# A change to a kernel

A Trainium2 kernel in raw Bass. Each change is traced through the code before it is run; then its result is given, and at the end why.

## The inputs

The reference program's inputs, by name, type and shape:

~~~text
dense_ctx: float32 [2048, 16]
ids: int32 [2048, 8]
tbl_0: float32 [1250, 1024]
tbl_1: float32 [1000, 1024]
tbl_2: float32 [1250, 1024]
tbl_3: float32 [12500, 1024]
tbl_4: float32 [1000, 1024]
tbl_5: float32 [1250, 1024]
tbl_6: float32 [12500, 1024]
tbl_7: float32 [1250, 1024]
W_top1: float32 [1040, 512]
b_top1: float32 [512]
W_top2: float32 [512, 256]
b_top2: float32 [256]
W_top3: float32 [256, 1]
L0_rec_Wn1: float32 [1024, 1024]
L0_rec_bn1: float32 [1024]
L0_rec_Wn2: float32 [1024, 1024]
L0_rec_bn2: float32 [1024]
L0_rec_Wa1: float32 [2048, 1024]
L0_rec_ba1: float32 [1024]
L0_rec_Wa2: float32 [1024, 1024]
L0_rec_ba2: float32 [1024]
L0_rec_Wo1: float32 [2048, 1024]
L0_rec_bo1: float32 [1024]
L0_rec_Wo2: float32 [1024, 1024]
L0_rec_bo2: float32 [1024]
L0_rec_not_idx: int32 [2]
L0_rec_and_pairs: int32 [2, 2]
L0_rec_or_pairs: int32 [1, 2]
~~~

## The kernel

This version passes the check below. Parts that the changes do not touch are left out, as marked.

~~~python
from contextlib import ExitStack
import numpy as np
import concourse.bass as bass
from concourse import mybir
B, F, H = 2048, 8, 1024
D, M1, M2 = 16, 512, 256
TABLE_ROWS = [1250, 1000, 1250, 12500, 1000, 1250, 12500, 1250]
TABLE_START = [sum(TABLE_ROWS[:f]) for f in range(F)]
ALL_ROWS = sum(TABLE_ROWS)
NOTS, AND_PAIRS, OR_PAIRS = 2, 2, 1
P = 128
KT = H // P
MT1, MT2 = M1 // P, M2 // P
BLOCK = 512
BLOCKS = B // BLOCK
RT = BLOCK // P
TILES = B // P
# ... lines 18 to 21 left out
C_PT = C_PX + SLOTS
# ... lines 23 to 30 stand in the diff
S_W3 = S_T2 + MT2
S_COLS = S_W3 + MT2
RING = 4
G_FOLD = 2 * KT
G_NOT = NOTS * 2 * KT
G_AND = AND_PAIRS * KT + MT1
G_OR = KT + 2 * MT1
G0_NOT = G_FOLD
G0_AND = G0_NOT + BLOCKS * G_NOT
G0_OR = G0_AND + BLOCKS * G_AND
R_NOT, R_AND, R_OR = NOTS * RT, 2 * AND_PAIRS * RT, 3 * RT
R0_NOT = RT
R0_AND = R0_NOT + BLOCKS * R_NOT + 2 * RT
R0_OR = R0_AND + BLOCKS * R_AND
T_OR = MT1 + MT2 + 1
T_STORES = 16 * (1 + BLOCKS * NOTS * RT // 2)
# ... lines 47 to 54 left out
U_N1, U_N2, U_FA, U_FO, U_WT, U_X, U_H, U_ALL, U_RA, U_RO, U_REM, U_JOB = 0, 1, 2, 3, 4, 5, 7, 9, 10, 11, 12, 13
# ... lines 56 to 59 left out
def build(nc, table, ids, fields, consts, smalls, bn2, wn1, wn2, pair_w, w2ta, w2to, wt1, wt1d,
          wt2, dense_t, out):
    fp32, fp16, i32 = mybir.dt.float32, mybir.dt.float16, mybir.dt.int32
    ALU, ACT, AX = mybir.AluOpType, mybir.ActivationFunctionType, mybir.AxisListType
    MAX = bass.bass_isa.ReduceOp.max
    ctx = ExitStack()
    with ctx:
        def sb(name, shape, dt=fp32):
            return ctx.enter_context(nc.sbuf_tensor(name, shape, dt))
        def sem(name):
            return ctx.enter_context(nc.semaphore(name))
        def dram(name, shape, dt=fp32):
            return nc.dram_tensor(name, shape, dt, kind="Internal").ap()
        t_rows = dram("t_rows", (NOTS * B, H))
        and_dram = dram("and_dram", (BLOCKS * P, MT1 * BLOCK))
        pair_split = dram("pair_split", (PAIR_SLICES, P, 2 * SLICE), fp16)
# ... lines 76 to 82 stand in the diff
        Fw = sb("Fw", [P, 2 * KT * M1], fp16)
        Wt = sb("Wt", [P, 2 * KT * M1], fp16)
        rows = sb("rows", [P, 2, H])
        acc = sb("acc", [P, MT1, BLOCK])
        tmp = sb("tmp", [P, 2, BLOCK])
        side = sb("side", [P, 2, BLOCK])
        cst = sb("cst", [P, K_COLS])
# ... lines 90 to 93 left out
        rem_w = sb("rem_w", [P, F + NOTS])
# ... lines 95 to 99 left out
        up = sb("up", [P, 16])
# ... lines 101 to 103 left out
        slice_max = sb("slice_max", [P, PAIR_SLICES])
        slice_down = sb("slice_down", [P, PAIR_SLICES])
        u_pair = sb("u_pair", [P, PAIR_SLICES])
# ... lines 107 to 113 stand in the diff
        Ts = Wt[:, :].rearrange("p (s h n) -> p s h n", s=KT // 2, h=2)
# ... lines 115 to 120 left out
        not_rows = as_rows(2).rearrange("p (s n) -> p s n", n=H)
        first_rows = [as_rows(3 - n // RT)[:, n % RT * H:(n % RT + 1) * H] for n in range(2 * RT)]
        job_in_f = as_rows(3)[:, 0:SLICE]
        job_out = as_rows(3)[:, SLICE:2 * SLICE].bitcast(fp16).rearrange("p (h n) -> p h n", h=2)
# ... lines 125 to 133 stand in the diff
        seen = [rows[:, 1, :], side_row]
# ... lines 135 to 141 stand in the diff
        fold_in = [sem(f"fold_in{s}") for s in range(RING)]
# ... lines 143 to 147 left out
        t_stored = [sem(f"t_stored{s}") for s in range(2)]
# ... lines 149 to 152 left out
        sp_holds = sem("sp_holds")
# ... lines 154 to 159 left out
        not_in = [sem(f"not_in{s}") for s in range(RT)]
# ... lines 161 to 163 left out
        row_in = [sem(f"row_in{s}") for s in range(2)]
        first_in = [sem(f"first_in{n}") for n in range(2 * RT)]
        wt_out, wt_back = sem("wt_out"), sem("wt_back")
        rem_stored = [sem(f"rem_stored{s}") for s in range(2)]
        rem_in, rem_t_in = sem("rem_in"), [sem(f"rem_t_in{j}") for j in range(NOTS)]
        rem_step, rem_summed = sem("rem_step"), sem("rem_summed")
        mm_full = sem("mm_full")
        act_freed = sem("act_freed")
        dve_freed = sem("dve_freed")
# ... lines 173 to 181 stand in the diff
        acc_step = sem("acc_step")
# ... lines 183 to 188 stand in the diff
                         fields.partition_broadcast(P)).then_inc(ints_in, 16)
            sp.dma_start(small[:, :], smalls).then_inc(smalls_in, 16)
            sp.dma_start(T32, wt1.rearrange("p (k n) -> p k n", k=KT)).then_inc(wt_in, 16)
            for n in range(G_FOLD):
                if n >= RING:
                    sp.wait_ge(mm_full, n - RING + 1)
                w = w2ta if n < KT else w2to
                sp.dma_start(fold_w[:, n % RING, :, :].rearrange("p k m -> p (k m)"), w[n % KT]).then_inc(fold_in[n % RING], 16)
                if n == 1:
                    sp.dma_start(W[:, 0:KT * 2 * H].bitcast(fp32), wn1).then_inc(wn1_in, 16)
                if n == RING:
# ... lines 200 to 206 stand in the diff
            sp.wait_ge(lo_done, IN_WT + KT // 2)
            sp.dma_start(wt_split, Wt[:, :]).then_inc(wt_out, 16)
            def job_load(i, c):
                sp.wait_ge(job_lo, i * 4 + (c + 1))
                sp.dma_start(job_in_f, pair_w[bass.ds(i * 4 + c, 1), :, :].rearrange("a p n -> (a p) n")).then_inc(job_read, 16)
# ... lines 212 to 215 left out
            def rem_store(i, t):
                sp.wait_ge(seen_done, i * SEEN + (1 + (t + 1) * F))
                sp.dma_start(rem_rows[bass.ds(i * BLOCK + t * P, P), :], rem_acc[:, t % 2, :]).then_inc(rem_stored[t % 2], 16)
            with sp.Fori(0, BLOCKS) as i:
                for j in range(NOTS):
                    job_load(i, 2 * j)
# ... lines 222 to 227 stand in the diff
                            job_store(i, 2 * j + 1)
                        g = G0_NOT + j * 2 * KT + KT + 2 * bt + 1
                        sp.wait_ge(act_freed, i * G_NOT + (g + 1))
                        sp.dma_start(t_rows[bass.ds(i * BLOCK + (j * B + bt * P), P), :],
                                     t_out[:, bt % 2, :]).then_inc(t_stored[bt % 2], 16)
                    rem_store(i, 2 * j + 1)
# ... lines 234 to 260 stand in the diff
                sp.wait_ge(tl_full, i * T_OR + 1)
                sp.wait_ge(y_out, i * 16 + 16)
# ... lines 263 to 273 stand in the diff
                pool.wait_ge(what, value)
                pool.sem_inc(pool_holds, 1)
# ... lines 276 to 278 left out
            def pair_row(tile, slot, buf, n, i=None, per=0):
                gather(rows[:, buf, :], table, ALL_ROWS - 1,
                       stage[:, tile // RT, tile % RT, C_PX + slot:C_PX + slot + 1]).then_inc(x_in[buf], 16)
# ... lines 282 to 296 left out
            with pool.Fori(0, BLOCKS) as i:
# ... lines 298 to 300 left out
                pool.tensor_copy(stage[:, 0, :, :], idx[:, bass.ds(i * RT, RT), :]).then_inc(staged, 1)
                pool.tensor_copy(stage[:, 1, :, :], idx[:, bass.ds(i * RT + RT, RT), :]).then_inc(staged, 1)
                hold(staged, i * 2 + 2)
                for j in range(NOTS):
                    asked = 5 + 3 * j
                    if j == 0:
                        hold(lo_done, IN_WT + KT // 2)
# ... lines 308 to 314 stand in the diff
                            if k == at:
# ... lines 316 to 320 left out
                        else:
                            hold(seen_done, i * SEEN + n)
                        gather(seen[n % 2], table, ALL_ROWS - 1,
                               stage[:, 0, t, C_ALL + f:C_ALL + f + 1]).then_inc(seen_in[n % 2], 16)
# ... lines 325 to 331 stand in the diff
                first_table(n)
            over_partitions(X_ALL, 1, 5 + 3 * NOTS * BLOCKS + 1)
            for s in range(2):
                hold(t_stored[s], T_STORES)
            for n in range(2 * RT):
                hold(first_in[n], 16)
                gather(first_rows[n], t_rows, NOTS * B - 1,
                       idx[:, n % RT, C_PT + n // RT:C_PT + n // RT + 1]).then_inc(first_in[n], 16)
# ... lines 340 to 351 stand in the diff
            used = BLOCKS * R_AND // 2
            with pool.Fori(0, BLOCKS) as i:
                for s in range(2):
                    hold(row_in[s], i * (16 * RT) + 16 * used)
                pool.tensor_copy(stage[:, 0, :, :], idx[:, bass.ds(i * RT, RT), :]).then_inc(staged, 1)
# ... lines 357 to 376 stand in the diff
                    if second_half and q == len(pairs) // 2:
                        second_half()
                    for pa, pb in ((0, 0), (0, 1), (1, 0)):
                        last = pe.matmul(bank, a(pa), b(pb), start=(n == 0), stop=(n == 3 * len(pairs) - 1))
                        n += 1
                return last
            for n in range(G_FOLD):
# ... lines 384 to 386 left out
                for k in range(KT):
                    last = pe.matmul(mm[:, n % RING, :], fold_w[:, n % RING, k, :], T32[:, k, :],
                                     start=(k == 0), stop=(k == KT - 1))
                last.then_inc(mm_full, 1)
            pe.wait_ge(bvec_ready, 1)
            for m in range(MT1):
                for k in range(KT):
                    last = pe.matmul(tl[:, 0, m:m + 1], T32[:, k, m * P:(m + 1) * P], bvec[:, k:k + 1],
# ... lines 395 to 407 stand in the diff
                        g = G0_NOT + j * 2 * KT + m
                        pe.wait_ge(act_freed, i * G_NOT + (g - RING + 1))
                        products(mm[:, g % RING, :],
                                 [(lambda h, k=k: W_not[:, m, h, k * P:(k + 1) * P],
                                   lambda h, k=k: X[:, j, h, k, :]) for k in range(KT)]).then_inc(mm_full, 1)
# ... lines 413 to 420 stand in the diff
                            g = G0_NOT + j * 2 * KT + KT + 2 * bt + nh
                            pe.wait_ge(act_freed, i * G_NOT + (g - RING + 1))
                            products(mm[:, g % RING, :],
                                     [(lambda h, k=k: Hb[:, h, k, bt * P:(bt + 1) * P],
                                       lambda h, k=k: W_not[:, KT + k, h, nh * HALF:(nh + 1) * HALF])
                                      for k in range(KT)]).then_inc(mm_full, 1)
            def pair_group(bank, m, s0, second_half=None):
                return products(mm[:, bank, :],
                                [(lambda h, k=k: W_pair[:, m, h, k * P:(k + 1) * P],
                                  lambda h, k=k: X[:, s0 + k // KT, h, k % KT, :]) for k in range(2 * KT)],
                                second_half)
            def top_group(bank, m, weights, x):
# ... lines 433 to 465 stand in the diff
                        pe.wait_ge(dve_freed, i * (2 * MT1) + (MT1 + m + 1))
# ... lines 467 to 477 stand in the diff
                pe.wait_ge(wt_back, 16)
                for m in range(MT1):
                    for q, (weights, x) in enumerate(((Ts, X[:, 2, :, :, :]), (Fs, Hb))):
# ... lines 481 to 487 left out
                        top_group(n % RING, m, weights, x).then_inc(mm_full, 1)
                        if q:
# ... lines 490 to 497 stand in the diff
                    for k in range(MT1):
                        last = pe.matmul(tl[:, m % 2, :], wt2s[:, k, m * P:(m + 1) * P], acc[:, k, :],
                                         start=(k == 0), stop=(k == MT1 - 1))
                    last.then_inc(tl_full, 1)
                pe.wait_ge(tl_freed, i * T_OR + (MT1 + MT2 + 1))
                for k in range(MT2):
                    last = pe.matmul(tl[0:1, 0, :], small[:, S_W3 + k:S_W3 + k + 1], tmp[:, k, :],
                                     start=(k == 0), stop=(k == MT2 - 1))
                last.then_inc(tl_full, 1)
# ... lines 507 to 518 stand in the diff
                A(dst, mm[:, n % RING, :], ACT.Copy).then_inc(act_freed, 1)
            def split_in_place(n, hi, whole, scale, ready):
# ... lines 521 to 523 left out
                A(copied[n % 2], whole, ACT.Copy).then_inc(copy_done, 1)
                act.wait_ge(copy_done, n + 1)
                A(hi, copied[n % 2], ACT.Copy, scale=up[:, scale:scale + 1]).then_inc(hi_done, 1)
            def slice_of(n):
# ... lines 528 to 530 left out
                src, c, base, ready = ((Fs, U_FA, IN_FA, 3) if n < IN_FO else
# ... lines 532 to 534 left out
            def split(n):
                hi, whole, scale, ready = slice_of(n)
# ... lines 537 to 543 left out
            for n in range(RING):
                split(IN_FA + n)
# ... lines 546 to 557 stand in the diff
                A(job_out[:, 0, :], job_in_f, ACT.Copy,
                  scale=up[:, U_JOB + c % 2:U_JOB + c % 2 + 1]).then_inc(job_hi, 1)
            with act.Fori(0, BLOCKS) as i:
                for j in range(NOTS):
                    for m in range(KT):
                        g = G0_NOT + j * 2 * KT + m
                        act.wait_ge(mm_full, i * G_NOT + (g + 1))
                        act.wait_ge(h_split, i * (NOTS * KT) + max(j * KT + m, 1))
                        for dst in (Hb[:, 0, m, :], tmp[:, m % 2, :]):
                            last = A(dst, mm[:, g % RING, :], ACT.Relu, bias=b_not[:, j, m:m + 1],
                                     scale=u[:, V_NOT1 + j:V_NOT1 + j + 1])
                        last.then_inc(act_freed, 1)
                        if m == 4:
# ... lines 571 to 595 stand in the diff
                        for dst in dsts:
# ... lines 597 to 604 stand in the diff
                    act.wait_ge(mm_full, i * G_AND + (g + 1))
                    A(acc[:, m, :], mm[:, g % RING, :], ACT.Copy,
                      scale=u[:, V_TOPA:V_TOPA + 1]).then_inc(act_freed, 1)
# ... lines 608 to 613 stand in the diff
            with act.Fori(0, BLOCKS) as i:
                for m in range(KT):
                    act.wait_ge(mm_full, i * G_OR + (G0_OR + m + 1))
# ... lines 617 to 619 left out
                    for dst in (Hb[:, 0, m, :], tmp[:, m % 2, :]):
                        last = A(dst, mm[:, m % RING, :], ACT.Relu, bias=b_pair[:, 1, m:m + 1],
# ... lines 622 to 631 stand in the diff
                    act.wait_ge(tl_full, i * T_OR + (1 + MT1 + m + 1))
                    A(tmp[:, m, :], tl[:, m % 2, :], ACT.Relu,
                      bias=small[:, S_T2 + m:S_T2 + m + 1]).then_inc(tl_freed, 1)
                act.wait_ge(tl_full, i * T_OR + (1 + T_OR))
                A(acc[0:1, 0, :], tl[0:1, 0, :], ACT.Copy).then_inc(y_ready, 1)
                act.wait_ge(y_ready, i + 2)
                act.sem_inc(tl_freed, 1)
        @block.vector
        def _(dve):
# ... lines 641 to 740 left out
            def col(t, c):
                return t[:, c:c + 1]
# ... lines 743 to 805 left out
            scale_from(U_FA, col(all_max, X_FA))
# ... lines 807 to 821 stand in the diff
            dve.wait_ge(max_known, 5)
            scale_from(U_FO, col(all_max, X_FO))
# ... lines 824 to 830 stand in the diff
                                   in1=small[:, S_T1:S_T1 + MT1], op0=ALU.mult, op1=ALU.add).then_inc(c1_ready, 1)
# ... lines 832 to 835 left out
            dve.wait_ge(wt_out, 16)
            def hidden_lo(m, count, i, per):
                dve.wait_ge(act_freed, i * per + count)
                V.tensor_tensor(Hb[:, 1, m, :], tmp[:, m % 2, :], Hb[:, 0, m, :], ALU.subtract).then_inc(h_split, 1)
# ... lines 840 to 854 left out
            with dve.Fori(0, BLOCKS) as i:
                for j in range(NOTS):
# ... lines 857 to 874 left out
                    for m in range(KT):
# ... lines 876 to 882 left out
                        if m in (0, 1, 3, 6):
                            t = (0, 1, 3, 6).index(m)
                            dve.wait_ge(not_in[t], i * (16 * NOTS) + 16 * (j + 2))
# ... lines 886 to 891 left out
                            slot_scales(1 - j, i, PER)
# ... lines 893 to 899 stand in the diff
                            g = G0_NOT + j * 2 * KT + KT + 2 * bt + nh
                            dve.wait_ge(mm_full, i * G_NOT + (g + 1))
# ... lines 902 to 907 stand in the diff
                        if bt == 1:
                            job_scale(2 * j + 1)
                        if bt:
# ... lines 911 to 918 left out
            dve.sem_inc(max_asked, 1)
            dve.wait_ge(max_known, 5 + 3 * NOTS * BLOCKS + 1)
            x_all = col(all_max, X_ALL)
# ... lines 922 to 928 stand in the diff
                step(V.tensor_scalar(bound, bound, x_all, float(2 * H), ALU.mult, ALU.mult))
                step(V.tensor_tensor(bound, bound, col(all_max, bias), ALU.add))
                step(V.tensor_scalar(bound, bound, float(pairs_n), None, ALU.mult))
# ... lines 932 to 937 left out
            for dst, a, b in ((V_TOPA, U_RA, U_FA), (V_TOPO, U_RO, U_FO), (V_TOPR, U_REM, U_WT)):
                step(V.tensor_tensor(col(u, dst), col(down, a), col(down, b), ALU.mult))
            dve.sem_inc(scaled, 1)
            with dve.Fori(0, BLOCKS) as i:
# ... lines 942 to 947 stand in the diff
                            t, p0 = tmp[:, m % 2, :], 3 * m
                            dve.wait_ge(act_freed, i * G_AND + (g + 1))
                            V.tensor_tensor(t, t, Hb[:, 0, m, :], ALU.add).then_inc(pair_step, 1)
                            dve.wait_ge(pair_step, i * (3 * KT) + (p0 + 1))
                            V.tensor_tensor(t, t, Hb[:, 1, m, :], ALU.add).then_inc(pair_step, 1)
                            dve.wait_ge(pair_step, i * (3 * KT) + (p0 + 2))
# ... lines 954 to 975 stand in the diff
                        n = 2 * m + q
                        dve.wait_ge(mm_full, i * G_OR + (G0_OR + KT + n + 1))
                        V.scalar_tensor_tensor(out=acc[:, m, :], in0=mm[:, n % RING, :], scalar=col(u, c),
                                               in1=acc[:, m, :], op0=ALU.mult, op1=ALU.add).then_inc(acc_step, 1)
# ... lines 980 to 993 stand in the diff
def by_partition(w):
    k, n = w.shape
    return np.ascontiguousarray(w.reshape(k // P, P, n).transpose(1, 0, 2)).reshape(P, k // P * n)
def kernel(**inputs):
    import concourse.bacc as bacc
    from concourse.bass_utils import run_bass_kernel_spmd
    a = {k: np.asarray(v) for k, v in inputs.items()}
    consts = np.zeros((P, K_COLS), np.float32)
    consts[:, K_FIELD:K_FIELD + F] = np.arange(F)
# ... lines 1003 to 1009 stand in the diff
# ... lines 1010 to 1035 left out
~~~

## The check

Each version is built for the chip and then run in the instruction-level simulator with its race detector on. The run must end, and the outputs must be finite and agree with the reference within bounds. A version can fail by a data race, a semaphore race, a deadlock, NaN or inf, wrong values, a read of memory that it has not written, or a refusal by the build. The simulator fills memory that was never written with NaN and refuses most reads of bytes that still belong to an earlier tile. The race detector takes semaphore waits and drains, with what follows from them, as order. Queue order serves between TensorE's matmuls and transposes, except in the row-tile case below; on another engine it does not order a compute instruction's write after an earlier compute instruction's read, whatever the distance. It also counts as data races, when nothing orders them, two engines on one PSUM bank and 32-partition quadrant, reads included; two matmuls from different row tiles of one tiling mode into one bank and quadrant; and two Pool instructions in which different Q7 cores both read or both write the same 16 partitions, the cores being counted from each operand's start partition. A wait on an engine's compute instruction covers its earlier compute instructions. Most reads of SBUF or PSUM bytes last written under another tensor's name are refused, padding included.

## Change 1, to the kernel above

~~~diff
--- before.py
+++ after.py
@@ -23,8 +23,8 @@
 C_ALL = C_PT + SLOTS
 COLS = C_ALL + F
 SKIP = 1 << 20
-K_FIELD, K_START, K_LAST, K_ROW, K_IDENT = 0, F, 2 * F, 3 * F, 3 * F + TILES
-K_COLS = K_IDENT + P
+K_FIELD, K_START, K_LAST, K_ROW = 0, F, 2 * F, 3 * F
+K_COLS = K_ROW + TILES
 S_N1, S_A1, S_O1, S_A2, S_O2 = 0, KT, 2 * KT, 3 * KT, 4 * KT
 S_T1 = 5 * KT
 S_T2 = S_T1 + MT1
@@ -76,7 +76,7 @@
         fo_split = dram("fo_split", (P, 2 * KT * M1), fp16)
         wt_split = dram("wt_split", (P, 2 * KT * M1), fp16)
         rem_rows = dram("rem_rows", (B, H))
-        token = dram("token", (7, P))
+        token = dram("token", (7, K_COLS))
         W = sb("W", [P, 16 * 2 * H], fp16)
         X = sb("X", [P, 4, 2, KT, BLOCK], fp16)
         Hb = sb("Hb", [P, 2, KT, BLOCK], fp16)
@@ -107,7 +107,7 @@
         b_not = sb("b_not", [P, NOTS, KT])
         b_pair = sb("b_pair", [P, 2, KT])
         field_run = sb("field_run", [P, 2])
-        ident = cst[:, K_IDENT:K_IDENT + P]
+        halves = sb("halves", [P, 2 * H], fp16)
         W_not = W[:, :].rearrange("p (s h n) -> p s h n", s=16, h=2)
         W_pair = W[:, :].rearrange("p (s h n) -> p s h n", s=KT, h=2)
         Fs = Fw[:, :].rearrange("p (s h n) -> p s h n", s=KT // 2, h=2)
@@ -125,9 +125,13 @@
         Fo32 = as_rows(3).rearrange("p (k n) -> p k n", k=KT)
         Fos = X[:, 3, :, :, :].rearrange("p h k n -> p (h k n)").rearrange("p (s h n) -> p s h n", s=KT // 2, h=2)
         rem_area = as_rows(3).rearrange("p (s n) -> p s n", n=H)
-        rem_sum, rem_t = rem_area[:, 0, :], [rem_area[:, 1 + j, :] for j in range(NOTS)]
+        rem_sum, rem_t = rem_area[:, 0, :], rem_area[:, 1, :]
         rem_acc = Wt[:, :].bitcast(fp32).rearrange("p (s n) -> p s n", n=H)
         wt2s = rem_area[:, 3, :].rearrange("p (k n) -> p k n", k=MT1)
+        pieces_first = acc[:, :, :].rearrange("p m n -> p (m n)").bitcast(fp16).rearrange("p (s n) -> p s n", n=2 * H)
+        first_halves = [pieces_first[:, s, :] for s in range(2)]
+        row_halves = [halves[:, :], rem_acc[:, 2, :].bitcast(fp16)]
+        or_halves = [halves[:, :], rem_area[:, 2, :].bitcast(fp16)]
         t_out = acc[:, :, :].rearrange("p m n -> p (m n)").rearrange("p (s n) -> p s n", n=H)
         bnb = rows[:, 0, :]
         side_row = side[:, :, :].rearrange("p a n -> p (a n)")
@@ -135,7 +139,6 @@
         copied = [rows[:, 1, :], side_row]
         wt1ds, dens = side[0:D, 0, :], side[0:D, 1, :]
         mm = ctx.enter_context(nc.psum_tensor("mm", [P, RING, BLOCK], fp32))
-        tp = ctx.enter_context(nc.psum_tensor("tp", [P, 2, BLOCK], fp32))
         tl = ctx.enter_context(nc.psum_tensor("tl", [P, 2, BLOCK], fp32))
         consts_in, smalls_in, ints_in = sem("consts_in"), sem("smalls_in"), sem("ints_in")
         bn2_in, wt_in = sem("bn2_in"), sem("wt_in")
@@ -173,9 +176,8 @@
         biased = sem("biased")
         h_split = sem("h_split")
         pair_step = sem("pair_step")
+        high, taken = sem("high"), sem("taken")
         turned = [sem("turned_a"), sem("turned_b")]
-        high = [sem("high_a"), sem("high_b")]
-        taken = [sem("taken_a"), sem("taken_b")]
         tl_full, tl_freed = sem("tl_full"), sem("tl_freed")
         h1_ready = sem("h1_ready")
         c1_ready, y_ready = sem("c1_ready"), sem("y_ready")
@@ -183,6 +185,11 @@
         block = ctx.enter_context(nc.Block())
         @block.sync
         def _(sp):
+            def turn(parts, r, slot, t, i=None, per=0):
+                sp.wait_ge(taken, (r if i is None else i * per + r) + 1)
+                sp.sem_inc(sp_holds, 1)
+                sp.dma_start_transpose(X[:, slot, :, :, t * P:(t + 1) * P].rearrange("p h k b -> p (h k) b"),
+                                       parts[r % 2]).then_inc(turned[r % 2], 16)
             sp.dma_start(cst[:, :], consts).then_inc(consts_in, 16)
             sp.dma_start(scr[:, 0:TILES * F].bitcast(i32), ids).then_inc(ints_in, 16)
             sp.dma_start(scr[:, TILES * F:TILES * F + F].bitcast(i32),
@@ -200,7 +207,9 @@
                     sp.dma_start(W[:, KT * 2 * H:2 * KT * 2 * H].bitcast(fp32), wn2).then_inc(wn2_in, 16)
                     sp.dma_start(bnb, bn2.partition_broadcast(P)).then_inc(bn2_in, 16)
                     for q, s in enumerate(t_stored + [and_out, y_out, job_stored] + rem_stored):
-                        sp.dma_start(token[q:q + 1, :], consts[0:1, 0:P]).then_inc(s, 16)
+                        sp.dma_start(token[q:q + 1, :], consts[0:1, :]).then_inc(s, 16)
+            for t in range(RT):
+                turn(first_halves, t, 0, t)
             sp.wait_ge(lo_done, IN_FO + KT // 2)
             sp.dma_start(fo_split, X[:, 3, :, :, :].rearrange("p h k n -> p (h k n)")).then_inc(fo_out, 16)
             sp.wait_ge(fo_out, 16)
@@ -222,6 +231,9 @@
                     job_store(i, 2 * j)
                     job_load(i, 2 * j + 1)
                     for bt in range(RT):
+                        if bt < RT // 2:
+                            for t in (2 * bt, 2 * bt + 1):
+                                turn(row_halves, R0_NOT + j * RT + t, 1 - j, t, i, R_NOT)
                         if bt == 1:
                             rem_store(i, 2 * j)
                         if bt == 2:
@@ -234,27 +246,35 @@
             sp.wait_ge(job_stored, 16 * (1 + PAIR_SLICES))
             def pair_slice(m, q):
                 sp.dma_start(W_pair[:, m, :, :].rearrange("p h n -> p (h n)"), pair_split[q]).then_inc(slice_in[m], 16)
-            for m in range(KT):
-                if m == 2:
-                    for n in range(2 * RT):
-                        sp.wait_ge(first_in[n], 32)
+            for m in range(2):
+                sp.wait_ge(mm_full, G0_NOT + (BLOCKS - 1) * G_NOT + 2 * KT + 2 * m + 2)
+                pair_slice(m, m)
+            for n in range(2 * RT):
+                turn(row_halves, R0_AND - 2 * RT + n, n // RT, n % RT)
+            for m in range(2, KT):
                 sp.wait_ge(mm_full, (G0_NOT + (BLOCKS - 1) * G_NOT + 2 * KT + 2 * m + 2) if m < KT // 2 else G0_AND)
                 pair_slice(m, m)
+            with sp.Fori(0, BLOCKS) as i:
+                for n in range(R_AND):
+                    pair, m = n // (2 * RT), n % (2 * RT)
+                    turn(row_halves, R0_AND + n, 2 * (1 - pair) + m // RT, m % RT, i, R_AND)
             sp.wait_ge(wt_out, 16)
             for s in range(2):
-                sp.wait_ge(t_stored[s], T_STORES)
                 sp.wait_ge(rem_stored[s], R_STORES)
+                sp.wait_ge(turned[s], 8 * R0_OR)
             sp.dma_start(Wt[:, :], wt_split).then_inc(wt_back, 16)
             for m in range(KT):
                 sp.wait_ge(mm_full, G0_AND + (BLOCKS - 1) * G_AND + KT + m + 1)
                 pair_slice(m, KT + m)
             sp.wait_ge(mm_full, G0_OR - MT1)
             def rem_load(i, t):
-                sp.wait_ge(turned[1], i * R_OR + (R0_OR - 2 * RT if t == 0 else R0_OR + t))
+                sp.wait_ge(taken, i * R_OR + (R0_OR - 2 * RT if t == 0 else R0_OR + t))
                 sp.dma_start(rem_sum, rem_rows[bass.ds(i * BLOCK + t * P, P), :]).then_inc(rem_in, 16)
                 sp.wait_ge(rem_summed, i * RT + (t + 1))
                 for j in range(NOTS):
-                    sp.dma_start(rem_t[j], t_rows[bass.ds(i * BLOCK + (j * B + t * P), P), :]).then_inc(rem_t_in[j], 16)
+                    if j:
+                        sp.wait_ge(rem_step, i * (NOTS * RT) + (NOTS * t + j))
+                    sp.dma_start(rem_t, t_rows[bass.ds(i * BLOCK + (j * B + t * P), P), :]).then_inc(rem_t_in[j], 16)
             with sp.Fori(0, BLOCKS) as i:
                 rem_load(i, 0)
                 sp.wait_ge(and_out, 16 * (1 + BLOCKS))
@@ -263,11 +283,17 @@
                 sp.sem_inc(sp_holds, 1)
                 sp.dma_start(dens, dense_t[:, bass.ds(i * BLOCK, BLOCK)]).then_inc(dense_in, 16)
                 sp.dma_start(acc[:, :, :].rearrange("p m n -> p (m n)"), and_dram[bass.ds(i * P, P), :]).then_inc(and_in, 16)
-                for t in range(1, RT):
-                    rem_load(i, t)
+                for t in range(RT):
+                    turn(or_halves, R0_OR + t, 2, t, i, R_OR)
+                    if t + 1 < RT:
+                        rem_load(i, t + 1)
+                for n in range(2 * RT):
+                    turn(or_halves, R0_OR + RT + n, n // RT, n % RT, i, R_OR)
                 sp.wait_ge(y_ready, i + 2)
                 sp.dma_start(out.rearrange("b o -> o b")[:, bass.ds(i * BLOCK, BLOCK)], acc[0:1, 0, :]).then_inc(y_out, 16)
             sp.wait_ge(y_out, 16 * (1 + BLOCKS))
+            for q in range(2):
+                sp.wait_ge(turned[q], 8 * (R0_OR + BLOCKS * R_OR))
         @block.gpsimd
         def _(pool):
             def hold(what, value):
@@ -308,7 +334,7 @@
                     for k in range(SEEN // NOTS):
                         if k == 2:
                             for t in range(RT):
-                                hold(turned[1], i * R_NOT + (j * RT + t + 1))
+                                hold(taken, i * R_NOT + (j * RT + t + 1))
                                 gather(not_rows[:, t, :], table, ALL_ROWS - 1,
                                        stage[:, j, t, C_NOT + 1 - j:C_NOT + 2 - j]).then_inc(not_in[t], 16)
                         for q, (at, c) in enumerate(((4, X_JOB), (7, X_ROW + 1 - j), (8, X_JOB + 1))):
@@ -325,7 +351,7 @@
             hold(job_stored, 16 * (1 + PAIR_SLICES))
             def first_table(n):
                 if n >= RT:
-                    hold(turned[1], R0_AND - 4 * RT + n + 1)
+                    hold(taken, R0_AND - 4 * RT + n + 1)
                 gather(first_rows[n], table, ALL_ROWS - 1,
                        idx[:, n % RT, C_PX + n // RT:C_PX + n // RT + 1]).then_inc(first_in[n], 16)
             for n in range(RT):
@@ -340,12 +366,12 @@
                 if n < RT:
                     first_table(RT + n)
             with pool.Fori(0, BLOCKS) as i:
-                hold(turned[1], i * R_AND + R0_AND)
+                hold(taken, i * R_AND + R0_AND)
                 pool.tensor_copy(stage[:, 0, :, :], idx[:, bass.ds(i * RT, RT), :]).then_inc(staged, 1)
                 pool.tensor_copy(stage[:, 1, :, :], idx[:, bass.ds(i * RT + RT, RT), :]).then_inc(staged, 1)
                 hold(staged, i * 2 + (2 * BLOCKS + 2))
                 for n in range(R_AND):
-                    hold(turned[1], i * R_AND + (R0_AND + n - 1))
+                    hold(taken, i * R_AND + (R0_AND + n - 1))
                     pair = 1 - n // (2 * RT)
                     pair_row((1 - pair) * RT + n % RT, 2 * pair + n // RT % 2, n % 2,
                              n // 2, i, 16 * R_AND // 2)
@@ -357,20 +383,15 @@
                 pool.tensor_copy(stage[:, 1, :, :], idx[:, bass.ds(i * RT + RT, RT), :]).then_inc(staged, 1)
                 hold(staged, i * 2 + (4 * BLOCKS + 2))
                 for n in range(2 * RT):
-                    hold(turned[1], i * R_OR + (R0_OR + (RT if n > 1 else 0) + n - 1))
+                    hold(taken, i * R_OR + (R0_OR + (RT if n > 1 else 0) + n - 1))
                     pair_row(RT + n % RT, 2 * AND_PAIRS + n // RT, n % 2, used + n // 2, i, 16 * RT)
         @block.tensor
         def _(pe):
             pe.wait_ge(consts_in, 16)
             pe.wait_ge(wt_in, 16)
-            def turn(src, r, i=None, per=0):
-                for h in range(2):
-                    if i is not None or r:
-                        pe.wait_ge(taken[h], r if i is None else i * per + r)
-                    for k in range(KT // 2):
-                        kk = h * (KT // 2) + k
-                        last = pe.transpose(tp[:, h, k * P:(k + 1) * P], src[:, kk * P:(kk + 1) * P], ident)
-                    last.then_inc(turned[h], 1)
+            def rows_turned(r, i=None, per=0):
+                for q in range(2):
+                    pe.wait_ge(turned[q], 8 * r if i is None else i * (8 * per) + 8 * r)
             def products(bank, pairs, second_half=None):
                 n = 0
                 for q, (a, b) in enumerate(pairs):
@@ -395,13 +416,9 @@
                                      start=(k == 0), stop=(k == KT - 1))
                 if m == MT1 - 1:
                     last.then_inc(tl_full, 1)
-                if m < RT:
-                    pe.wait_ge(not_in[m], 16)
-                    turn(not_rows[:, m, :], m)
             with pe.Fori(0, BLOCKS) as i:
                 for j in range(NOTS):
-                    for h in range(2):
-                        pe.wait_ge(taken[h], i * R_NOT + (R0_NOT + j * RT))
+                    rows_turned(R0_NOT + j * RT, i, R_NOT)
                     if j == 0:
                         pe.wait_ge(lo_done, IN_N2)
                     for m in range(KT):
@@ -413,8 +430,6 @@
                     if j == 0:
                         pe.wait_ge(lo_done, IN_N2 + KT)
                     for bt in range(RT):
-                        pe.wait_ge(not_in[bt], i * (16 * NOTS) + 16 * (j + 2))
-                        turn(not_rows[:, bt, :], R0_NOT + j * RT + bt, i, R_NOT)
                         if bt == 0:
                             pe.wait_ge(h_split, i * (NOTS * KT) + (j * KT + KT + 1))
                         for nh in range(2):
@@ -433,33 +448,26 @@
                 return products(mm[:, bank, :],
                                 [(lambda h, k=k: weights[:, k // 2, h, (k % 2) * M1 + m * P:(k % 2) * M1 + (m + 1) * P],
                                   lambda h, k=k: x[:, h, k, :]) for k in range(KT)])
-            for n in range(2 * RT):
-                pe.wait_ge(first_in[n], 32)
-                turn(first_rows[n], R0_AND - 2 * RT + n)
             with pe.Fori(0, BLOCKS) as i:
                 for pair in range(AND_PAIRS):
                     def vectors_whole():
-                        for h in range(2):
-                            pe.wait_ge(taken[h], i * R_AND + (R0_AND + pair * 2 * RT))
+                        rows_turned(R0_AND + pair * 2 * RT, i, R_AND)
+                    rows_turned(R0_AND + pair * 2 * RT - RT, i, R_AND)
                     for m in range(KT):
                         g = G0_AND + pair * KT + m
                         pe.wait_ge(slice_in[m], 16)
                         pe.wait_ge(act_freed, i * G_AND + (g - RING + 1))
                         pair_group(g % RING, m, 2 * pair, None if m else vectors_whole).then_inc(mm_full, 1)
-                        n = pair * 2 * RT + m
-                        pe.wait_ge(row_in[n % 2], i * (16 * R_AND // 2) + 16 * (n // 2 + 1))
-                        turn(rows[:, n % 2, :], R0_AND + n, i, R_AND)
                 pe.wait_ge(h_split, i * (2 * KT) + (SPLIT_NOT + 2 * KT))
                 for m in range(MT1):
                     g = G0_AND + AND_PAIRS * KT + m
                     pe.wait_ge(act_freed, i * G_AND + (g - RING + 1))
                     top_group(g % RING, m, Fs, Hb).then_inc(mm_full, 1)
-            used = BLOCKS * R_AND // 2
             pe.wait_ge(act_freed, G0_OR)
             with pe.Fori(0, BLOCKS) as i:
                 def vectors_whole():
-                    for h in range(2):
-                        pe.wait_ge(taken[h], i * R_OR + R0_OR)
+                    rows_turned(R0_OR, i, R_OR)
+                rows_turned(R0_OR - RT, i, R_OR)
                 for m in range(KT):
                     pe.wait_ge(slice_in[m], 32)
                     if m < RING:
@@ -467,11 +475,7 @@
                     else:
                         pe.wait_ge(act_freed, i * KT + (G0_OR + m - RING + 1))
                     pair_group(m % RING, m, 0, None if m else vectors_whole).then_inc(mm_full, 1)
-                    if m % 2:
-                        pe.wait_ge(rem_summed, i * RT + (m // 2 + 2))
-                        turn(rem_sum, R0_OR + m // 2, i, R_OR)
-                for h in range(2):
-                    pe.wait_ge(taken[h], i * R_OR + (R0_OR + RT))
+                rows_turned(R0_OR + RT, i, R_OR)
                 pe.wait_ge(dense_in, i * 16 + 16)
                 pe.wait_ge(top_in, 32)
                 pe.wait_ge(fo_in, 16)
@@ -490,8 +494,6 @@
                             pe.wait_ge(tl_freed, i * T_OR + max(m, 1))
                             pe.matmul(tl[:, m % 2, :], wt1ds[:, m * P:(m + 1) * P], dens,
                                       start=True, stop=True).then_inc(tl_full, 1)
-                        pe.wait_ge(row_in[n % 2], i * (16 * RT) + 16 * (used + n // 2 + 1))
-                        turn(rows[:, n % 2, :], R0_OR + RT + n, i, R_OR)
                 pe.wait_ge(h1_ready, i * MT1 + MT1)
                 for m in range(MT2):
                     pe.wait_ge(tl_freed, i * T_OR + (MT1 + m))
@@ -507,12 +509,10 @@
         @block.scalar
         def _(act):
             A = nc.scalar.activation
-            def take(r, slot, t, scale, i=None, per=0):
-                for h in range(2):
-                    act.wait_ge(turned[h], (r if i is None else i * per + r) + 1)
-                    A(X[:, slot, 0, h * KT // 2:(h + 1) * KT // 2, t * P:(t + 1) * P],
-                      tp[:, h, :].rearrange("p (k b) -> p k b", k=KT // 2),
-                      ACT.Copy, scale=up[:, scale:scale + 1]).then_inc(high[h], 1)
+            def take(parts, r, src, scale, i=None, per=0):
+                if i is not None or r >= 2:
+                    act.wait_ge(turned[r % 2], 16 * (r // 2) if i is None else i * (8 * per) + 16 * (r // 2))
+                A(parts[r % 2][:, 0:H], src, ACT.Copy, scale=up[:, scale:scale + 1]).then_inc(high, 1)
             def fold_out(n):
                 act.wait_ge(mm_full, n + 1)
                 dst = F32[:, n, :] if n < KT else Fo32[:, n - KT, :]
@@ -546,12 +546,14 @@
                 fold_out(RING + KT + n)
             act.wait_ge(slot_scaled, 1)
             for t in range(RT):
-                take(t, 0, t, U_X)
+                act.wait_ge(not_in[t], 16)
+                take(first_halves, t, not_rows[:, t, :], U_X)
                 split(IN_FO + t)
             act.wait_ge(tl_full, 1)
             for n in range(IN_WT, IN_WT + KT // 2):
                 split(n)
             act.wait_ge(fo_out, 16)
+            act.wait_ge(wt_out, 16)
             def job(i, c):
                 act.wait_ge(job_scaled, i * 4 + (c + 1))
                 act.wait_ge(job_stored, i * 64 + 16 * (c + 1))
@@ -571,25 +573,32 @@
                             job(i, 2 * j)
                     act.wait_ge(slot_scaled, i * NOTS + (j + 2))
                     for bt in range(RT):
-                        take(R0_NOT + j * RT + bt, 1 - j, bt, U_X + 1 - j, i, R_NOT)
                         act.wait_ge(t_stored[bt % 2], i * (16 * NOTS * RT // 2) + 16 * (1 + j * RT // 2 + bt // 2))
                         for nh in range(2):
                             g = G0_NOT + j * 2 * KT + KT + 2 * bt + nh
                             act.wait_ge(biased, i * (NOTS * KT) + (j * KT + 2 * bt + nh + 1))
                             A(t_out[:, bt % 2, nh * HALF:(nh + 1) * HALF], mm[:, g % RING, :],
                               ACT.Tanh).then_inc(act_freed, 1)
+                            t = 2 * bt + nh
+                            if t < RT:
+                                act.wait_ge(not_in[t], i * (16 * NOTS) + 16 * (j + 2))
+                                take(row_halves, R0_NOT + j * RT + t, not_rows[:, t, :], U_X + 1 - j, i, R_NOT)
                         if bt == 1:
                             job(i, 2 * j + 1)
             for s in range(2):
                 act.wait_ge(t_stored[s], T_STORES)
             act.wait_ge(scaled, 6)
             for n in range(2 * RT):
-                take(R0_AND - 2 * RT + n, n // RT, n % RT, U_ALL)
+                act.wait_ge(first_in[n], 32)
+                take(row_halves, R0_AND - 2 * RT + n, first_rows[n], U_ALL)
             act.wait_ge(scaled, 7)
             with act.Fori(0, BLOCKS) as i:
                 for pair in range(AND_PAIRS):
                     for m in range(KT):
                         g = G0_AND + pair * KT + m
+                        n = pair * 2 * RT + m
+                        act.wait_ge(row_in[n % 2], i * (16 * R_AND // 2) + 16 * (n // 2 + 1))
+                        take(row_halves, R0_AND + n, rows[:, n % 2, :], U_ALL, i, R_AND)
                         act.wait_ge(mm_full, i * G_AND + (g + 1))
                         act.wait_ge(h_split, i * (2 * KT) + (SPLIT_NOT + pair * KT + m - 1))
                         dsts = ((Hb[:, 0, m, :],) if pair == 0 else ()) + (tmp[:, m % 2, :],)
@@ -597,8 +606,6 @@
                             last = A(dst, mm[:, g % RING, :], ACT.Relu, bias=b_pair[:, 0, m:m + 1],
                                      scale=u_pair[:, m:m + 1])
                         last.then_inc(act_freed, 1)
-                        n = pair * 2 * RT + m
-                        take(R0_AND + n, 2 * (1 - pair) + m // RT, m % RT, U_ALL, i, R_AND)
                 act.wait_ge(and_out, i * 16 + 16)
                 for m in range(MT1):
                     g = G0_AND + AND_PAIRS * KT + m
@@ -608,6 +615,7 @@
                 act.wait_ge(act_freed, i * G_AND + (G0_AND + G_AND))
                 act.dma_start(and_dram[bass.ds(i * P, P), :],
                               acc[:, :, :].rearrange("p m n -> p (m n)")).then_inc(and_out, 16)
+            used = BLOCKS * R_AND // 2
             act.dma_start(Fw[:, :], fo_split).then_inc(fo_in, 16)
             act.dma_start(wt2s, wt2.rearrange("p (k n) -> p k n", k=MT1)).then_inc(top_in, 16)
             act.dma_start(wt1ds, wt1d).then_inc(top_in, 16)
@@ -622,10 +630,12 @@
                                  scale=u_pair[:, KT + m:KT + m + 1])
                     last.then_inc(act_freed, 1)
                     if m % 2:
-                        take(R0_OR + m // 2, 2, m // 2, U_REM, i, R_OR)
+                        act.wait_ge(rem_summed, i * RT + (m // 2 + 2))
+                        take(or_halves, R0_OR + m // 2, rem_sum, U_REM, i, R_OR)
                 for m in range(MT1):
                     for n in (2 * m, 2 * m + 1):
-                        take(R0_OR + RT + n, n // RT, n % RT, U_ALL, i, R_OR)
+                        act.wait_ge(row_in[n % 2], i * (16 * RT) + 16 * (used + n // 2 + 1))
+                        take(or_halves, R0_OR + RT + n, rows[:, n % 2, :], U_ALL, i, R_OR)
                     act.wait_ge(tl_freed, i * T_OR + (m + 2))
                     A(acc[:, m, :], acc[:, m, :], ACT.Relu, bias=c1[:, m:m + 1]).then_inc(h1_ready, 1)
                 for m in range(MT2):
@@ -807,15 +817,10 @@
             dve.sem_inc(scaled, 1)
             for n in range(KT // 2):
                 lo_in_place(IN_FA + n, Fs[:, n, :, :])
-            def take(r, slot, t, scale, i=None, per=0):
-                for h in range(2):
-                    half = slice(h * KT // 2, (h + 1) * KT // 2)
-                    dve.wait_ge(high[h], (r if i is None else i * per + r) + 1)
-                    V.scalar_tensor_tensor(out=X[:, slot, 1, half, t * P:(t + 1) * P],
-                                           in0=tp[:, h, :].rearrange("p (k b) -> p k b", k=KT // 2),
-                                           scalar=col(up, scale),
-                                           in1=X[:, slot, 0, half, t * P:(t + 1) * P],
-                                           op0=ALU.mult, op1=ALU.subtract).then_inc(taken[h], 1)
+            def take(parts, r, src, scale, i=None, per=0):
+                dve.wait_ge(high, (r if i is None else i * per + r) + 1)
+                V.scalar_tensor_tensor(out=parts[r % 2][:, H:2 * H], in0=src, scalar=col(up, scale),
+                                       in1=parts[r % 2][:, 0:H], op0=ALU.mult, op1=ALU.subtract).then_inc(taken, 1)
             dve.wait_ge(act_freed, G_FOLD)
             sized(X_FO, f32_slices(Fos, range(KT // 2)))
             ask()
@@ -824,7 +829,7 @@
             scale_from(U_WT, col(all_max, X_WT))
             dve.sem_inc(scaled, 2)
             for t in range(RT):
-                take(t, 0, t, U_X)
+                take(first_halves, t, not_rows[:, t, :], U_X)
                 lo_in_place(IN_FO + t, Fos[:, t, :, :])
             dve.wait_ge(tl_full, 1)
             V.scalar_tensor_tensor(out=c1[:, :], in0=tl[:, 0, 0:MT1], scalar=invc[:, 0:1],
@@ -893,7 +898,6 @@
                         if m < SEEN_FIRST:
                             see(i, j * (SEEN // NOTS) + m)
                     for bt in range(RT):
-                        take(R0_NOT + j * RT + bt, 1 - j, bt, U_X + 1 - j, i, R_NOT)
                         if bt == 2:
                             job_rest(2 * j + 1)
                         for nh in range(2):
@@ -902,6 +906,9 @@
                             V.scalar_tensor_tensor(out=mm[:, g % RING, :], in0=mm[:, g % RING, :],
                                                    scalar=col(u, V_NOT2 + j), in1=bnb[:, nh * HALF:(nh + 1) * HALF],
                                                    op0=ALU.mult, op1=ALU.add).then_inc(biased, 1)
+                            t = 2 * bt + nh
+                            if t < RT:
+                                take(row_halves, R0_NOT + j * RT + t, not_rows[:, t, :], U_X + 1 - j, i, R_NOT)
                             see(i, j * (SEEN // NOTS) + SEEN_FIRST + 2 * bt + nh + max(bt - 1, 0))
                         if bt == 0:
                             job_max(2 * j + 1)
@@ -922,7 +929,7 @@
             scale_from(U_ALL, x_all)
             dve.sem_inc(scaled, 1)
             for n in range(2 * RT):
-                take(R0_AND - 2 * RT + n, n // RT, n % RT, U_ALL)
+                take(row_halves, R0_AND - 2 * RT + n, first_rows[n], U_ALL)
             for c, bias, k, pairs_n, s in ((U_RA, X_BA1, 0, AND_PAIRS, S_A1), (U_RO, X_BO1, 1, OR_PAIRS, S_O1)):
                 bound = col(rowmax, 0)
                 step(V.tensor_reduce(bound, slice_max[:, k * KT:(k + 1) * KT], AX.X, ALU.max))
@@ -942,6 +949,8 @@
                 for pair in range(AND_PAIRS):
                     for m in range(KT):
                         g = G0_AND + pair * KT + m
+                        n = pair * 2 * RT + m
+                        take(row_halves, R0_AND + n, rows[:, n % 2, :], U_ALL, i, R_AND)
                         if pair == 0:
                             hidden_lo(m, g + 1, i, G_AND)
                         else:
@@ -954,22 +963,19 @@
                             V.tensor_copy(Hb[:, 0, m, :], t).then_inc(pair_step, 1)
                             dve.wait_ge(pair_step, i * (3 * KT) + (p0 + 3))
                             V.tensor_tensor(Hb[:, 1, m, :], t, Hb[:, 0, m, :], ALU.subtract).then_inc(h_split, 1)
-                        take(R0_AND + pair * 2 * RT + m, 2 * (1 - pair) + m // RT, m % RT, U_ALL, i, R_AND)
             dve.wait_ge(c1_ready, 1)
             with dve.Fori(0, BLOCKS) as i:
                 for m in range(KT):
                     hidden_lo(m, G0_OR + m + 1, i, KT)
-                    if m % 2 == 0:
-                        t = m // 2
-                        dve.wait_ge(rem_in, i * (16 * RT) + 16 * (t + 1))
-                        for j in range(NOTS):
-                            dve.wait_ge(rem_t_in[j], i * (16 * RT) + 16 * (t + 1))
-                            V.scalar_tensor_tensor(out=rem_sum, in0=rem_t[j], scalar=col(rem_w, F + j), in1=rem_sum,
-                                                   op0=ALU.mult, op1=ALU.add).then_inc(rem_step, 1)
-                            dve.wait_ge(rem_step, i * (NOTS * RT) + (NOTS * t + j + 1))
+                    t, j = m // 2, m % 2
+                    dve.wait_ge(rem_in, i * (16 * RT) + 16 * (t + 1))
+                    dve.wait_ge(rem_t_in[j], i * (16 * RT) + 16 * (t + 1))
+                    V.scalar_tensor_tensor(out=rem_sum, in0=rem_t, scalar=col(rem_w, F + j), in1=rem_sum,
+                                           op0=ALU.mult, op1=ALU.add).then_inc(rem_step, 1)
+                    dve.wait_ge(rem_step, i * (NOTS * RT) + (NOTS * t + j + 1))
+                    if j:
                         dve.sem_inc(rem_summed, 1)
-                    else:
-                        take(R0_OR + m // 2, 2, m // 2, U_REM, i, R_OR)
+                        take(or_halves, R0_OR + t, rem_sum, U_REM, i, R_OR)
                 dve.wait_ge(and_in, i * 16 + 16)
                 for m in range(MT1):
                     for q, c in enumerate((V_TOPR, V_TOPO)):
@@ -980,14 +986,14 @@
                         dve.wait_ge(acc_step, i * (3 * MT1) + (3 * m + q + 1))
                         dve.sem_inc(dve_freed, 1)
                         if q == 0:
-                            take(R0_OR + RT + n, n // RT, n % RT, U_ALL, i, R_OR)
+                            take(or_halves, R0_OR + RT + n, rows[:, n % 2, :], U_ALL, i, R_OR)
                     dve.wait_ge(tl_full, i * T_OR + (1 + m + 1))
                     V.scalar_tensor_tensor(out=acc[:, m, :], in0=acc[:, m, :], scalar=invc[:, 0:1],
                                            in1=tl[:, m % 2, :], op0=ALU.mult, op1=ALU.add).then_inc(acc_step, 1)
                     dve.wait_ge(acc_step, i * (3 * MT1) + (3 * m + 3))
                     dve.sem_inc(tl_freed, 1)
                     n = 2 * m + 1
-                    take(R0_OR + RT + n, n // RT, n % RT, U_ALL, i, R_OR)
+                    take(or_halves, R0_OR + RT + n, rows[:, n % 2, :], U_ALL, i, R_OR)
 def weight_slices(w):
     k, m = w.shape
     return np.ascontiguousarray(w.reshape(k // P, P, m // P, P).transpose(2, 1, 0, 3)).reshape(m // P, P, k)
@@ -1003,7 +1009,6 @@
     consts[:, K_START:K_START + F] = TABLE_START
     consts[:, K_LAST:K_LAST + F] = [n - 1 for n in TABLE_ROWS]
     consts[:, K_ROW:K_ROW + TILES] = np.arange(B).reshape(TILES, P).T
-    consts[:, K_IDENT:] = np.eye(P)
     w_top1, w_z = a["W_top1"], a["W_top1"][:H]
     names = ["L0_rec_bn1", "L0_rec_ba1", "L0_rec_bo1", "L0_rec_ba2", "L0_rec_bo2", "b_top1", "b_top2"]
     smalls = [a[n].reshape(-1, P).T for n in names] + [a["W_top3"].reshape(MT2, P).T]
~~~

### Trace

**Step 1. Hunks in order.**
- Constants: `K_IDENT` goes; `K_COLS` = 24+16 = 40. `token` becomes (7, 40).
- `halves` [P, 2048] fp16 is new; `ident` goes. `rem_t` becomes one row. New views are `first_halves` (acc), `row_halves` (halves, Wt row 2) and `or_halves` (halves, X slot 3 row 2).
- PSUM `tp` goes. `high` and `taken` become single semaphores; `turned` now counts DMA completions.
- SP: `turn` issues `dma_start_transpose`, at start, in the NOT loop, before AND, in AND and in OR; waits change before the Wt reload and in `rem_load`.
- Pool: holds on `turned[1]` become holds on `taken`.
- PE: transposes go; `rows_turned` is added; row waits go.
- ACT: `take` writes the high half, with row waits moved here, plus `wt_out`.
- DVE: `take` writes the low half; the remainder sum is one step per m.
- Host: the identity goes.

**Step 2. Counts.** RT=4, KT=8, R_NOT=8, R_AND=16, R_OR=12; R0_NOT=4, R0_AND=4+32+8=44, R0_OR=44+64=108. `turned[r % 2]` gains 16 per transpose. For even r, 8r is exactly the r/2 completions of each parity. Every `rows_turned` argument (4, 8, 40, 44, 48, 52, 104, 108, 112) is a multiple of four. Could two DMAs fill one count together? `take` r waits for `16 * (r // 2)` on its parity, meaning r-2 has landed, and `turn` r waits for `taken` r+1. One transpose per semaphore is in flight, so the Trainium skill's warning on DMA semaphores (DMA page) is met.

**Step 3. Transpose operands.** The source is [128, 2048] fp16. The destination `p (h k) b` is [128, 16, 128], where the h step 4096 equals eight k steps of 512, so the merge is legal. Offsets are t·256 bytes, aligned to 32. The page on DMA asks for an HWDGE issuer, an SBUF destination, two-byte data and 16-partition multiples; all hold. All transposes come from SP, one stream, so the corruption of two streams does not arise. Column block h·8+k of row b lands at X[p,h,k,b], the old layout. The builder's handling of a 3-D output is not printed.

**Step 4. First four rows.** ACT waits `not_in[t]`, writes acc, then DVE waits `high` and writes the second half. r=2 waits `turned[0]` ≥ 16. SP has issued every fold load before its turns, and neither engine needs the later `fo_split` for them. Does `t_out`, also in acc, overwrite a piece being read? PE passes `rows_turned(4)` (32 on each) before the first NOT group, and ACT's tanh follows that through `mm_full`. Whether `scr` shares acc is in left-out lines.

**Step 5. NOT loop.** SP at bt=0 needs r=4,5; ACT takes each after its own tanh and DVE after its own `biased`. SP then waits `act_freed`, already coming. At bt=1 ACT needs only the token on `t_stored[1]`, takes r=6 after `turned[0]` ≥ 48 (r=4, issued at bt=0), then r=7. `rem_store` and `job_store` come after; ACT's bt=2 needs the store of bt=0, already issued. No cycle. j=0 writes slot 1, last read by the earlier block's j=1 first layer; second-layer `mm_full` precedes the take. j=1 writes slot 0, whose j=0 readers are likewise finished. Pool refills `not_rows` t after `taken` j·4+t+1, hence after both readers. Last block, j=1: r=32..35.

Wt row 2 is written only after ACT's `wt_out` wait; `rem_acc` stores use rows 0 and 1.

**Step 6. Between NOT and AND.** SP loads two slices, then turns r=36..43. ACT has waited `t_stored`, `scaled` 6 and `first_in` 32; none needs a later SP instruction. r=36 waits 288 = 18 even transposes, 0..34. Pool's `first_table(4)` holds `taken` 44-16+5=33, which is r=32, the last read of that row. The slices for m=2..7 wait at most G0_AND, all NOT groups, so SP is not blocked by AND.

**Step 7. AND.** ACT now takes n before `mm_full` of g. Does pair 0, m=0 let SP overwrite slot 2 under PE? Its last readers were the previous block's pair 1, whose eight groups ACT already waited for. Pair 1 writes slots 0 and 1 after ACT waited for pair 0's eight. A middle trip, i=1 pair 1 m=5: r=44+13+16=73, slot 1, columns t=1. Pool holds `taken` 43+n, so r=42+n has left the same row buffer. PE's pair 1 waits 48 and, for the second half, 52; the next block waits 56 and 60. The last pair yields r=100..107 for OR.

**Step 8. Wt reload and lost `t_stored` waits.** SP's `t_stored` waits are gone, yet `rem_load` reads `t_rows`. SP waits `turned[s]` ≥ 864; those transposes followed `taken`, which followed ACT takes issued after `T_STORES`. That chain closes the question. The same wait ends reads of Wt row 2 before `wt_back`.

**Step 9. OR.** The single `rem_t`: j=1 waits `rem_step` 8i+2t+1, DVE's use of j=0; the next t waits `rem_summed`, after j=1. DVE's m=0 needs only relu 0, not `and_in`, so SP's new block in `rem_load(i,0)` resolves. `rem_load(i,1)` follows turn 0, with `taken` 109 meaning ACT and DVE both read `rem_sum`. r=109 writes X slot 3 row 2; rem_sum, rem_t and wt2s hold rows 0, 1 and 3. Slot 3's AND readers ended before ACT left AND.

ACT takes 2m and 2m+1 before `tl_freed`; DVE takes 2m+1 last. ACT's 2m+1 needs r-2, taken at trip m-1. Pool row 2 holds 113, r=112 taken, and row 0 of block 1 holds 119, r=118. PE's top groups wait 112; slots 0 and 1 are rewritten only after ACT saw all eight pair groups. Block 1's first half waits 116. The end waits 1248 = 8·156, all transposes.

**Step 10. Space.** Named large tensors: W 65536, X 65536, Hb, Fw and Wt 16384 each, rows and acc 8192 each, tmp and side 4096 each: 204800. `halves` adds 4096, giving 208896. About 208 KiB leaves about 3,900 for the small tensors. Printed: cst 160, small 192, up 64, b_not 64, b_pair 64, three pair tensors 192 in all, rem_w 40, field_run 8. `idx` and `stage` are left out, so the total cannot be closed. Net growth is 3584 bytes. PSUM shrinks to six banks.

**Step 11. Operands.** DVE's two SBUF inputs both start at partition 0, and GpSimd gains no PSUM operand. Scales are ready: ACT waits `slot_scaled` or `scaled` before takes. The hi/lo arithmetic is unchanged by transposing after the split.

**Step 12. Weighing.** No printed path shows a race, cycle or wrong count. The riskiest access is the transpose into X slots that PE has just read; in AND the earlier `act.wait_ge(mm_full, i * G_AND + (g + 1))` waits close it. The remaining doubts are the small-tensor space, any scratch sharing acc, and the builder's 3-D transpose. The forecast is a pass.

Verdict before the run: it passes the check (chance of passing: 74 in 100).

### Result

The version passed the check. It also gave the right result on a Trainium2 chip.

## Why change 1 passed

A near version failed with a semaphore race:

~~~text
SemaphoreRace: The program ends on core 0 but no engine of the core is ordered after these semaphore increments. Wait for each on core 0 before the program ends (a plain Pool drain also waits for Pool's own DMAs):
  semaphore $182 turned_a: SP (I-602) (incremented it to 1248)
  semaphore $183 turned_b: SP (I-606) (incremented it to 1248)
~~~

From that version to this one:

~~~diff
--- before.py
+++ after.py
@@ -188,4 +188,5 @@
             def turn(parts, r, slot, t, i=None, per=0):
                 sp.wait_ge(taken, (r if i is None else i * per + r) + 1)
+                sp.sem_inc(sp_holds, 1)
                 sp.dma_start_transpose(X[:, slot, :, :, t * P:(t + 1) * P].rearrange("p h k b -> p (h k) b"),
                                        parts[r % 2]).then_inc(turned[r % 2], 16)
@@ -292,4 +293,6 @@
                 sp.dma_start(out.rearrange("b o -> o b")[:, bass.ds(i * BLOCK, BLOCK)], acc[0:1, 0, :]).then_inc(y_out, 16)
             sp.wait_ge(y_out, 16 * (1 + BLOCKS))
+            for q in range(2):
+                sp.wait_ge(turned[q], 8 * (R0_OR + BLOCKS * R_OR))
         @block.gpsimd
         def _(pool):
~~~

The easiest place to break it was the move of order from PE transposes to SP's `dma_start_transpose`. Readers, buffer reuse and the program's end must all follow DMA completions. `turn` waits `taken` r+1, and ACT's `take` r waits `16 * (r // 2)` on its parity. So one transpose per semaphore is in flight, and `8 * r` in `rows_turned` means every earlier one has landed. This agrees with the Trainium skill: only the full count of 16 shows landed data, and a wait that counts only some of the DMAs in flight on one semaphore can pass before those have landed.

The last OR block still turns r=148 to 155, rows for a block that does not exist. PE's last wait is 8·148 = 1184 and ACT's last are 16·77 = 1232. Nothing in the loops waits for the final completion of either parity, 1248.

The near version lacked the closing loop, and the message names exactly `turned_a` and `turned_b`, "incremented it to 1248", with no engine ordered after them. Here `sp.wait_ge(turned[q], 8 * (R0_OR + BLOCKS * R_OR))` waits 8·(108 + 48) = 1248. The deciding rule comes from the message: some engine of the core must be ordered after each DMA's increment before the program ends. The added `sp.sem_inc(sp_holds, 1)` is not named by it; its separate effect was not run.

The trace in hindsight. The forecast was right. Step 9 decided the point the near version missed: "The end waits 1248 = 8·156, all transposes". Steps 2, 5, 6, 7 and 8 supply the counts for buffer reuse and the Wt reload; recounted, they hold. Step 3 left the builder's 3-D transpose open, step 4 whether `scr` shares `acc`, and step 10 the space of tensors not printed. The pass shows the build accepts the transpose and the space, and that no fault arises from the `acc` sharing in the run. Step 9 also rests on an unprinted first increment of `rem_summed`, since `i * RT + (t + 1)` asks for 1 before any printed one. The trace did not examine `sp_holds`.

To carry over. When engine instructions become DMAs with their own semaphores, compare the last increment of each semaphore with the largest wait on it, including prefetches of a final loop trip that nothing consumes.
